# A change to a kernel

A Trainium2 kernel in Tile for eight cores. Each change is traced through the code before it is run; then its result is given, and at the end why.

## The inputs

From the reference program:

~~~python
kernel_name = 'mk_prb_d1_jaxref_r4_c99b77'
~~~

The reference program's inputs, by name, type and shape, before any split over the cores:

~~~text
L0_attn_hidden_states: bfloat16 [4, 2048, 256]
L0_attn_Wq: bfloat16 [256, 256]
L0_attn_bq: bfloat16 [256]
L0_attn_Wk: bfloat16 [256, 256]
L0_attn_bk: bfloat16 [256]
L0_attn_Wv: bfloat16 [256, 256]
L0_attn_bv: bfloat16 [256]
L0_attn_Wo: bfloat16 [256, 256]
L0_attn_bo: bfloat16 [256]
L0_ffn_wg: bfloat16 [256, 16]
L0_ffn_bg: bfloat16 [16]
L0_ffn_w1: bfloat16 [16, 256, 64]
L0_ffn_b1: bfloat16 [16, 64]
L0_ffn_w2: bfloat16 [16, 64, 256]
L0_ffn_b2: bfloat16 [16, 256]
L0_ffn_gamma: bfloat16 [256]
L0_ffn_beta: bfloat16 [256]
~~~

## The kernel

This version passes the check below.

~~~python
import numpy as np
import ml_dtypes
import concourse.bass as bass
from concourse import mybir
BF = mybir.dt.bfloat16
F32 = mybir.dt.float32
F32R = mybir.dt.float32r
I32 = mybir.dt.int32
A = mybir.ActivationFunctionType
OP = mybir.AluOpType
AX = mybir.AxisListType
ET = mybir.EngineType
ALPHA = 3.6
L_LO, L_HI = 1e-30, 1e30
QBS = [(0, 512, range(4)), (512, 256, range(4)), (768, 256, (0, 1)), (768, 128, (2, 3)), (896, 128, (2, 3))]
WIDTH = 1536
def input_shard_spec():
    return {"L0_attn_hidden_states": (("core_a", "core_b"), None, None)}
def _table():
    r = np.arange(128)
    ident = np.eye(128)
    blk = (r[:, None] // 32 == r[None, :] // 32)
    cmask = (r[None, :] == 32 * (r[:, None] // 32) + 16)
    g16 = (r[:, None] % 16 == r[None, :] % 16)
    tri = r[:, None] < r[None, :]
    col16 = (r % 32 == 16)[:, None]
    return np.concatenate([ident, blk, cmask, col16, g16, tri], axis=1).astype(ml_dtypes.bfloat16)
def kernel(tc, ins, outs):
    from contextlib import ExitStack
    with ExitStack() as st:
        st.enter_context(tc.manual_schedule(engines={ET.PE, ET.Activation, ET.DVE, ET.Pool}))
        _body(tc, ins, outs, st)
def _body(tc, ins, outs, st):
    from contextlib import ExitStack
    nc = tc.nc
    names = ["hidden_states", "Wq", "bq", "Wk", "bk", "Wv", "bv", "Wo", "bo"]
    x, Wq, bq, Wk, bk, Wv, bv, Wo, bo = [ins["L0_attn_" + n] for n in names]
    wg, bg, w1, b1, w2, b2, gamma, beta = [
        ins["L0_ffn_" + n] for n in ["wg", "bg", "w1", "b1", "w2", "b2", "gamma", "beta"]]
    out = outs[0]
    GROUPS = [list(range(8))]
    V, S, G, P, Y = nc.vector, nc.scalar, nc.gpsimd, nc.tensor, nc.sync
    tab = nc.inline_tensor(_table(), name="const_tab")
    halves = nc.inline_tensor(np.repeat(np.arange(8) % 2, 128).reshape(8, 128, 1).astype(np.float32), name="half_tab")
    cp = st.enter_context(tc.tile_pool(name="const", bufs=1))
    pm = st.enter_context(tc.psum_pool(name="pm", bufs=1, reuse_waits="tile"))
    qtmp = st.enter_context(tc.tile_pool(name="qtmp", bufs=2, reuse_waits="tile"))
    ph = st.enter_context(tc.tile_pool(name="phase", bufs=1, reuse_waits="tile"))
    pre = ExitStack()
    wp = pre.enter_context(tc.tile_pool(name="wp", bufs=1))
    cols = [0]
    def mm(o, l, r, start, stop, **k):
        cols[0] += r.free_size() * r.partition_size() // 128
        P.matmul(o, lhsT=l, rhs=r, start=start, stop=stop, **k)
    def tr(o, i, idn):
        cols[0] += 128
        P.transpose(o, i, idn)
    pid = nc.sync.partition_id()
    half = nc.sync.snap(pid % 2)
    other = nc.sync.snap(1 - half)
    x_sb = cp.tile([128, 2, 8, 256], BF, name="x_sb")
    xs = x_sb[:].rearrange("p o t d -> p (o t) d")
    xv = x.rearrange("b (h p t) d -> (b h) p t d", h=2, p=128)
    def xload(o, t0):
        hv = half if o == 0 else other
        Y.dma_start(out=x_sb[:, o, t0:t0 + 4], in_=xv[bass.ds(hv, 1)][:, :, t0:t0 + 4, :].rearrange("o p t d -> p (o t) d"))
    consts = cp.tile([128, 641], BF, name="consts")
    wn = {nm: (cp if nm == "o" else wp).tile([128, 2, 256], BF, name="wn_" + nm) for nm in "kqvo"}
    def wload(nm, w, eng):
        eng.dma_start(out=wn[nm][:], in_=w.rearrange("(c p) d -> p c d", p=128))
    w1_bf = wp.tile([128, 2, 16, 64], BF, name="w1_bf")
    S.dma_start(out=consts[:, 0:385], in_=tab[:, 0:385])
    xload(0, 0)
    wload("k", Wk, S)
    wload("q", Wq, S)
    xload(0, 4)
    rows = wp.tile([1, 512], BF, name="rows")
    Y.dma_start(out=rows[:, 0:256], in_=bq.rearrange("(o n) -> o n", o=1))
    wload("v", Wv, Y)
    b1_row = wp.tile([1, 1024], BF, name="b1_row")
    for c in range(2):
        Y.dma_start(out=w1_bf[:, c], in_=w1[:, c * 128:(c + 1) * 128, :].rearrange("e p f -> p e f"))
    xload(1, 0)
    xload(1, 4)
    Y.dma_start(out=b1_row[:], in_=b1.rearrange("(o e) f -> o (e f)", o=1))
    wload("o", Wo, Y)
    Y.dma_start(out=consts[:, 385:641], in_=tab[:, 385:641])
    h_sb = cp.tile([128, 1], F32, name="h_sb")
    Y.dma_start(out=h_sb[:], in_=halves[bass.ds(pid, 1)].rearrange("o p k -> p (o k)"))
    wg_sb = cp.tile([128, 2, 16], BF, name="wg_sb")
    Y.dma_start(out=wg_sb[:], in_=wg.rearrange("(c p) e -> p c e", p=128))
    bv_row = cp.tile([1, 256], BF, name="bv_row")
    Y.dma_start(out=bv_row[:], in_=bv.rearrange("(o n) -> o n", o=1))
    def bcast(ap1d, n, name):
        t = cp.tile([128, n], BF, name=name)
        Y.dma_start(out=t[:], in_=ap1d[:].partition_broadcast(128))
        return t
    bg_b = bcast(bg, 16, "bg_b")
    w2_sb = cp.tile([128, 8, 256], BF, name="w2_sb")
    Y.dma_start(out=w2_sb[:], in_=w2.rearrange("(c two) f d -> (two f) c d", two=2))
    b2_sb = cp.tile([16, 256], BF, name="b2_sb")
    Y.dma_start(out=b2_sb[:], in_=b2[:, :])
    bo_b = bcast(bo, 256, "bo_b")
    ga_b = bcast(gamma, 256, "ga_b")
    be_b = bcast(beta, 256, "be_b")
    ident, blk, cmask = consts[:, 0:128], consts[:, 128:256], consts[:, 256:384]
    g16, tri = consts[:, 385:513], consts[:, 513:641]
    WkT = cp.tile([128, 2, 4, 4, 32], F32R, name="WkT", tag="WkT")
    WqT = cp.tile([128, 2, 4, 4, 32], F32R, name="WqT", tag="WqT")
    WvT = cp.tile([128, 2, 256], F32R, name="WvT")
    WoT = cp.tile([128, 2, 256], BF, name="WoT")
    xn = cp.tile([128, 8, 256], F32R, name="xn")
    xnT = cp.tile([128, 2, 2048], F32R, name="xnT", tag="big")
    v_aug = cp.tile([128, 16, 16, 32], BF, name="v_aug")
    k_aug = [cp.tile([128, 2048], F32R, name=f"k_aug{g}") for g in range(4)]
    q_aug = [cp.tile([128, 1024], F32R, name=f"q_aug{g}") for g in range(4)]
    hT = cp.tile([128, 8, 1024], BF, name="hT")
    kap = cp.tile([128, 4], F32, name="kap")
    bd = cp.tile([128, 4, 128], BF, name="bd")
    cb = cp.tile([128, 4], F32, name="cb")
    bq_pad = cp.tile([128, 4], F32, name="bq_pad")
    b1_sb = cp.tile([128, 8], F32, name="b1_sb")
    col16 = cp.tile([128, 1], F32, name="col16")
    identr = cp.tile([128, 128], F32R, name="identr")
    identf = cp.tile([128, 128], F32, name="identf")
    st6 = cp.tile([128, 16, 6], F32, name="st6")
    mv = cp.tile([128, 16, 2], F32, name="mv")
    rstd = cp.tile([128, 16], F32, name="rstd")
    nmr = cp.tile([128, 16], F32, name="nmr")
    eps = cp.tile([128, 1], F32, name="eps")
    mhalf = cp.tile([128, 4], F32, name="mhalf")
    okall = cp.tile([128, 8, 16], F32, name="okall")
    V.memset(okall[:], 1.0)
    okl = cp.tile([128, 5], F32, name="okl")
    lcp = cp.tile([128, 8, 16], F32, name="lcp")
    w1_sb = wp.tile([128, 2, 1024], F32R, name="w1_sb")
    sq = wp.tile([128, 2, 2, 512], BF, name="sq")
    onec = wp.tile([128, 1], BF, name="onec")
    def misc(dt=F32, n=512):
        return pm.tile([128, n], dt, name="mi", tag="mi")
    def bank2():
        return pm.tile([128, 512], F32, name="av", tag="av")
    def kproj_mm(g, tch, ps):
        for c in range(2):
            mm(ps, WkT[:, c, g].rearrange("p h i -> p (h i)"), xnT[:, c, tch * 512:(tch + 1) * 512], c == 0, c == 1)
    def kproj_ev(g, tch, ps):
        V.tensor_scalar(k_aug[g][:, tch * 512:(tch + 1) * 512], ps, col16[:, 0:1], None, OP.add)
    def qproj_a(g, qh, ps):
        for c in range(2):
            mm(ps, WqT[:, c, g].rearrange("p h i -> p (h i)"), xnT[:, c, qh * 512:(qh + 1) * 512], c == 0, c == 1)
        qs = qproj_ev(g, ps)
        return qs, square(qs, G)
    def qproj_ev(g, ps):
        qs = qtmp.tile([128, 512], F32, name="qs")
        V.tensor_scalar(qs[:], ps, bq_pad[:, g:g + 1], 0.25, OP.add, OP.mult)
        return qs
    def square(qs, eng):
        q2 = qtmp.tile([128, 512], BF, name="q2")
        eng.tensor_tensor(q2[:], qs[:], qs[:], OP.mult)
        return q2
    def qproj_b(g, qh, qs, q2, cps):
        mm(cps, bd[:, g, :], q2[:], True, True)
        V.scalar_tensor_tensor(q_aug[g][:, qh * 512:(qh + 1) * 512], cps, cb[:, g:g + 1], qs[:], OP.add, OP.add)
    with tc.psum_pool(name="pp", bufs=3, reuse_waits="tile") as pp:
        def duo(dt=F32):
            return pp.tile([128, 1024 if dt != BF else 2048], dt, name="duo", tag="duo")
        V.memset(eps[:], 1e-5)
        warm = wp.tile([128, 1], F32, name="warm")
        S.activation(warm[:], eps[:], A.Sqrt)
        zero = wp.tile([128, 512], BF, name="zero")
        V.memset(zero[:], 0.0)
        V.memset(WkT[:].bitcast(F32), 0.0)
        V.memset(WqT[:].bitcast(F32), 0.0)
        V.memset(onec[:], 1.0)
        V.memset(mhalf[:], -0.5)
        phalf = wp.tile([128, 4], F32, name="phalf")
        V.memset(phalf[:], 0.5)
        bqp = wp.tile([1, 4, 4, 32], BF, name="bqp")
        V.memset(bqp[:], 0.0)
        G.memset(v_aug[:, 0:2, :, 16:32], 1.0)
        G.memset(sq[:], 0.0)
        V.tensor_copy(identr[:], ident)
        V.tensor_copy(col16[:], consts[:, 384:385])
        def warmup(n, ps=None):
            ps = misc() if ps is None else ps
            for _ in range(n):
                mm(ps[:, 0:512], zero[:, 0:128], zero[:], True, True)
        def aggr(t):
            V.bn_aggr(mv[:, t, :], st6[:, t, :])
        def stats(t0, n):
            for t in range(t0, t0 + n):
                V.bn_stats(st6[:, t, :], xs[:, t, :])
                if t > t0:
                    aggr(t - 1)
            aggr(t0 + n - 1)
        def root_own(t0):
            S.activation(rstd[:, t0:t0 + 4], mv[:, t0:t0 + 4, 1], A.Sqrt, bias=eps[:, 0:1])
        def rn_other(t0):
            r4 = rstd[:, t0:t0 + 4]
            G.tensor_scalar(r4, mv[:, t0:t0 + 4, 1], 1e-5, None, OP.add)
            G.tensor_tensor(r4, r4, mhalf[:], OP.pow)
        def norm(eng, dst, t):
            if eng is S:
                S.activation(dst, xs[:, t, :], A.Identity, bias=nmr[:, t:t + 1], scale=rstd[:, t:t + 1])
            else:
                eng.tensor_scalar(dst, xs[:, t, :], mv[:, t, 0:1], rstd[:, t:t + 1], OP.subtract, OP.mult)
        def transp(t0, order):
            tps = [misc()[:].bitcast(F32R), bank2()[:].bitcast(F32R)]
            for j in order:
                for c in range(2):
                    tr(tps[c][:, j * 128:(j + 1) * 128], xn[:, t0 + j, c * 128:(c + 1) * 128], identr[:])
            return [(xnT[:, c, t0 * 128:t0 * 128 + 512], tps[c]) for c in range(2)]
        def wtrans(nm):
            ps = duo(BF)
            for dc in range(2):
                for fc in range(2):
                    tr(ps[:, dc * 256 + fc * 128:dc * 256 + (fc + 1) * 128], wn[nm][:, fc, dc * 128:(dc + 1) * 128], ident)
            src = ps[:, 0:512].rearrange("p (c f) -> p c f", c=2)
            if nm == "v":
                return WvT[:], src
            dst = (WkT if nm == "k" else WqT)[:].rearrange("p c g h i -> p c (g h) i")[:, :, :, 0:16]
            S.copy(dst, src.rearrange("p c (h i) -> p c h i", i=16))
        def expert_mm(ps, c8, qh):
            for c in range(2):
                mm(ps[:, qh * 512:(qh + 1) * 512], w1_sb[:, c, c8 * 128:(c8 + 1) * 128],
                   xnT[:, c, qh * 512:(qh + 1) * 512], c == 0, c == 1)
        def gelu(ps, c8):
            S.activation(hT[:, c8, :], ps[:], A.Gelu, bias=b1_sb[:, c8:c8 + 1])
        def expert_in(c8):
            ps = duo()
            for qh in range(2):
                expert_mm(ps, c8, qh)
            gelu(ps, c8)
        warmup(4)
        wtrans("k")
        wtrans("q")
        warmup(3)
        wv_copy = wtrans("v")
        for i, w in enumerate((WkT, WqT)):
            wv_ = w[:].rearrange("p c g h i -> p c (g h) i")[:, :, :, 0:16]
            G.tensor_tensor(sq[:, i].rearrange("p c (h i) -> p c h i", i=32)[:, :, :, 0:16], wv_, wv_, OP.mult)
        stats(0, 4)
        root_own(0)
        V.bn_stats(st6[:, 4, :], xs[:, 4, :])
        V.tensor_copy(bqp[:, :, :, 0:16], rows[:, 0:256].rearrange("o (g h i) -> o g h i", g=4, h=4))
        V.reciprocal(rstd[:, 0:4], rstd[:, 0:4])
        aggr(4)
        V.scalar_tensor_tensor(nmr[:, 0:4], mv[:, 0:4, 0], -1.0, rstd[:, 0:4], OP.mult, OP.mult)
        for c in range(2):
            G.tensor_copy(w1_sb[:, c], w1_bf[:, c].rearrange("p e f -> p (e f)"))
        norm(S, xn[:, 0], 0)
        norm(V, xn[:, 2], 2)
        norm(V, xn[:, 3], 3)
        norm(S, xn[:, 1], 1)
        S.copy(*wv_copy)
        warmup(3)
        kps = duo()
        for i in range(2):
            for g in range(4):
                for c in range(2):
                    mm(kps[:, i * 4 + g:i * 4 + g + 1], sq[:, i, c, g * 128:(g + 1) * 128], onec[:], c == 0, c == 1)
        for g in range(4):
            mm(kps[:, 16 + g:17 + g], bqp[:, g].rearrange("o h i -> o (h i)"), onec[0:1, :], True, True)
        warmup(3)
        halves_ = transp(0, (0, 2, 3, 1))
        stats(5, 3)
        root_own(4)
        for half_ in halves_:
            S.copy(*half_)
        S.activation(warm[:], eps[:], A.Gelu)
        t1 = wp.tile([128, 4], F32, name="t1")
        t2 = wp.tile([128, 4], BF, name="t2")
        V.tensor_copy(kap[:], kps[:, 0:4])
        V.tensor_copy(bq_pad[:], kps[:, 16:20])
        V.tensor_tensor(t1[:], bq_pad[:], bq_pad[:], OP.mult)
        V.reciprocal(rstd[:, 4:8], rstd[:, 4:8])
        norm(V, xn[:, 4], 4)
        norm(G, xn[:, 7], 7)
        V.tensor_tensor(t1[:], t1[:], kps[:, 4:8], OP.add)
        for t in range(5, 7):
            norm(V, xn[:, t], t)
        V.scalar_tensor_tensor(nmr[:, 4:8], mv[:, 4:8, 0], -1.0, rstd[:, 4:8], OP.mult, OP.mult)
        V.scalar_tensor_tensor(t2[:], t1[:], 0.0625, kap[:], OP.mult, OP.mult)
        vm, qk = duo(), duo()
        mps = vm[:, 512:1024]
        warmup(2, vm)
        qps = qk[:, 0:512]
        for c in range(2):
            mm(qps, WqT[:, c, 0].rearrange("p h i -> p (h i)"), xnT[:, c, 0:512], c == 0, c == 1)
        halves_ = transp(4, (0, 1, 3, 2))
        mm(mps[:, 0:4], blk, t2[:], True, True)
        for c8 in range(8):
            mm(mps[:, 8 + c8:9 + c8], b1_row[:, c8 * 128:(c8 + 1) * 128], onec[0:1, :], True, True)
        e0 = duo()
        expert_mm(e0, 0, 0)
        S.copy(*halves_[0])
        V.tensor_copy(*halves_[1])
        expert_mm(e0, 0, 1)
        V.tensor_copy(b1_sb[:], mps[:, 8:16])
        mu = wp.tile([128, 4], F32, name="mu")
        V.tensor_scalar(mu[:], mps[:, 0:4], 1e-12, None, OP.max)
        G.tensor_tensor(mu[:], mu[:], phalf[:], OP.pow)
        gelu(e0, 0)
        expert_in(1)
        qs = qproj_ev(0, qps)
        q2 = square(qs, V)
        expert_in(2)
        rmu = wp.tile([128, 4], F32, name="rmu")
        V.reciprocal(rmu[:], mu[:])
        V.tensor_scalar(cb[:], mu[:], col16[:, 0:1], -0.5 * ALPHA, OP.mult, OP.mult)
        V.scalar_tensor_tensor(rmu[:], rmu[:], -0.5 * ALPHA, kap[:], OP.mult, OP.mult)
        for g in range(4):
            V.tensor_scalar(bd[:, g, :], cmask, rmu[:, g:g + 1], None, OP.mult)
        xo = ph.tile([128, 8, 256], F32R, name="xo", tag="base")
        stats(8, 4)
        rn_other(8)
        for c8 in range(3, 8):
            expert_in(c8)
        ps = misc()
        qproj_b(0, 0, qs, q2, ps[:])
        ps = duo()[:, 0:512]
        kproj_mm(0, 0, ps)
        kproj_ev(0, 0, ps)
        for t0, vps in ((0, bank2()), (2, misc())):
            for j in range(2):
                for c in range(2):
                    mm(vps[:, j * 256:(j + 1) * 256], xnT[:, c, (t0 + j) * 128:(t0 + j + 1) * 128], WvT[:, c, :], c == 0, c == 1)
            V.tensor_copy(v_aug[:, t0:t0 + 2, :, 0:16], vps[:].rearrange("p (t h i) -> p t h i", t=2, i=16))
        for t in range(2, 16, 2):
            G.memset(v_aug[:, t:t + 2, :, 16:32], 1.0)
        G.tensor_copy(identf[:], ident)
    pre.close()
    pS = st.enter_context(tc.psum_pool(name="pS", bufs=2, reuse_waits="tile"))
    prb = st.enter_context(tc.tile_pool(name="prb", bufs=4, reuse_waits="tile"))
    osb = st.enter_context(tc.tile_pool(name="osb", bufs=2, reuse_waits="tile"))
    lp = st.enter_context(tc.tile_pool(name="late", bufs=1, reuse_waits="tile"))
    base = ph.tile([128, 8, 256], F32, name="base", tag="base")
    send = lp.tile([128, 8 * 256 + 16], BF, name="send")
    onq = lp.tile([128, 8, 256], BF, name="onq")
    G.memset(onq[:], 0.0)
    maskT = ph.tile([16, 1024], BF, name="maskT")
    def pack(qbs):
        banks = []
        for bi, (q0, w, gs) in enumerate(qbs):
            r = 512 // w
            for g in gs:
                for k0 in range(0, 16, r):
                    for h in range(4):
                        banks.append([(bi, g, k0 + j, h, j * w, w, q0) for j in range(r)])
        chunks = []
        for i in range(0, len(banks), WIDTH // 512):
            part_ = banks[i:i + WIDTH // 512]
            ch = [(u[:4] + (512 * n + u[4],) + u[5:], u[4]) for n, b_ in enumerate(part_) for u in b_]
            ch.sort(key=lambda e: (e[0][0], e[0][1], e[1]))
            chunks.append(([e[0] for e in ch], 512 * len(part_)))
        return chunks
    def normalise(q0, w, g, o):
        nt, t0 = w // 128, q0 // 128
        ps = misc(F32R)
        for t in range(nt):
            tr(ps[:, t * 128:(t + 1) * 128], o[:, t * 128:(t + 1) * 128], identr[:])
        pv = ps[:, 0:w].rearrange("p (t h i) -> p t h i", t=nt, h=4).bitcast(F32)
        lv = lcp[:, t0:t0 + nt, 4 * g:4 * g + 4]
        rl = osb.tile([128, 4, 4], F32, name="rl")
        V.tensor_scalar(lv, pv[:, :, :, 16], 1e-35, None, OP.max)
        V.reciprocal(rl[:, 0:nt], lv)
        dst = onq[:, t0:t0 + nt, g * 64:(g + 1) * 64].rearrange("p t (h i) -> p t h i", h=4)
        V.tensor_tensor(dst, pv[:, :, :, 0:16], rl[:, 0:nt].unsqueeze(3).to_broadcast([128, nt, 4, 16]), OP.mult)
        if q0 + w < 1024 or g < 3:
            within(okall[:, t0:t0 + nt, 4 * g:4 * g + 4], lv)
    def within(ok, lv):
        V.tensor_scalar(ok, lv, L_HI, None, OP.is_le)
        V.scalar_tensor_tensor(ok, lv, L_LO, ok, OP.is_ge, OP.mult)
    def attention(qbs, lanes, done):
        chunks = pack(qbs)
        av, left = {}, {}
        hist = []
        urgent, held, heavy = [], [], [False]
        quads = {}
        def collect(ch, p):
            for (bi, g, kt, h, c, w, q0) in ch[0]:
                quads.setdefault((bi, g, kt), []).append((h, p, c, w))
        def avs(i, drain=False):
            summed = 0
            for key in sorted(k for k in quads if len(quads[k]) == 4):
                bi, g, kt = key
                if (bi, g) not in av:
                    av[bi, g] = pm.tile([128, 512], F32, name="av", tag="av")
                    left[bi, g] = 16
                first, last = left[bi, g] == 16, left[bi, g] == 1
                for h, p, c, w in sorted(quads.pop(key), key=lambda e: e[0]):
                    mm(av[bi, g][32 * h:32 * h + 32, 0:w], v_aug[:, kt, 4 * g + h, :], p[:, c:c + w],
                       first, last, tile_position=(0, 32 * h))
                left[bi, g] -= 1
                summed += 1
                if last:
                    o = osb.tile([128, 512], F32R, name="o")
                    V.tensor_copy(o[:, 0:w], av[bi, g][:, 0:w])
                    urgent.append((i, bi, g, o))
                    if not drain:
                        state["quads"] = summed
                        return True
            state["quads"] = summed
        def step(i):
            if held:
                if next(held[0]) != "hold":
                    held.pop()
                return
            if urgent and urgent[0][0] < i:
                _, bi, g, o = urgent.pop(0)
                q0, w, _ = qbs[bi]
                normalise(q0, w, g, o)
                done(bi, g)
                return
            if i <= 20 or not (lanes[1] or lanes[0]):
                order = (0, 1)
            elif i % 2 and lanes[0]:
                order = (0, 1)
            elif state["heavy"]:
                order = () if i % 4 else (1,)
            else:
                order = (1, 0)
            for ln in order:
                while lanes[ln]:
                    try:
                        if next(lanes[ln][0]) == "hold":
                            held.append(lanes[ln][0])
                        return
                    except StopIteration:
                        lanes[ln].pop(0)
        spare = 0
        for i, ch in enumerate(chunks):
            s = pS.tile([128, WIDTH], F32, name="s")
            for n in (min(spare, 512), spare - 512):
                if n > 0:
                    mm(s[:, 0:n], w2_sb[:, 0, 0:128], w2_sb[:, 0:2].rearrange("p c d -> p (c d)")[:, 0:n], True, True)
            for (bi, g, kt, h, c, w, q0) in ch[0]:
                mm(s[:, c:c + w], k_aug[g][32 * h:32 * h + 32, kt * 128:(kt + 1) * 128],
                   q_aug[g][32 * h:32 * h + 32, q0:q0 + w], True, True, tile_position=(32 * h, 0))
            p = prb.tile([128, WIDTH], BF, name="p")
            S.activation(p[:, :ch[1]], s[:, :ch[1]], A.Exp)
            hist.append((ch, p))
            if len(hist) > 2:
                collect(*hist.pop(0))
            waits = avs(i)
            if i == 0 and lanes[0]:
                fill_v(4, bank2())
                continue
            if i == 1 and lanes[0]:
                step(i)
                fill_v(6, bank2())
                continue
            c0 = cols[0]
            step(i)
            heavy[0] = cols[0] - c0 >= 800
            spare = max(0, ((1024 if waits else 768) if i < 150 else 704) - cols[0] + c0)
        while hist:
            collect(*hist.pop(0))
        avs(len(chunks), True)
        while urgent or any(lanes):
            step(len(chunks) + 1)
    def fill_v(t0, ps=None):
        ps = misc() if ps is None else ps
        for j in range(2):
            for c in range(2):
                mm(ps[:, j * 256:(j + 1) * 256], xnT[:, c, (t0 + j) * 128:(t0 + j + 1) * 128], WvT[:, c, :], c == 0, c == 1)
        V.tensor_copy(v_aug[:, t0:t0 + 2, :, 0:16], ps[:].rearrange("p (t h i) -> p t h i", t=2, i=16))
    def fill_k(tch):
        ps = misc()
        kproj_mm(0, tch, ps[:])
        kproj_ev(0, tch, ps[:])
    def fill_x(t0, c):
        ps = misc(F32R)
        for j in range(4):
            tr(ps[:, j * 128:(j + 1) * 128], xo[:, t0 - 8 + j, c * 128:(c + 1) * 128], identr[:])
        V.tensor_copy(xnT[:, c, t0 * 128:t0 * 128 + 512], ps[:])
    def rest():
        def idle():
            pass
        query = prep_q(1, 0)
        def late():
            for t in range(8, 12):
                norm(V, xo[:, t - 8], t)
        def last():
            stats(12, 4)
            rn_other(12)
            for t in range(12, 16):
                norm(G, xo[:, t - 8], t)
            G.tensor_tensor(nmr[:, 8:16], mv[:, 8:16, 0], rstd[:, 8:16], OP.mult)
            G.tensor_scalar(nmr[:, 8:16], nmr[:, 8:16], -1.0, None, OP.mult)
        for f, *a in [(fill_k, 1), (late,), (last,), (fill_x, 8, 0), (fill_x, 8, 1), (idle,), (fill_k, 2), (idle,), (fill_v, 8),
                      (fill_x, 12, 0), (fill_x, 12, 1), (fill_k, 3), (fill_v, 10), (idle,), (next, query), (fill_v, 12),
                      (prep_k1,), (next, query), (fill_v, 14), (idle,)]:
            f(*a)
            yield
    def prep_k1():
        next(state["keys 1"])
    def prep_k(g):
        for tch in range(4):
            ps = misc()
            kproj_mm(g, tch, ps[:])
            kproj_ev(g, tch, ps[:])
            yield
    def prep_q(g, qh):
        ps = misc()
        qs, q2 = qproj_a(g, qh, ps[:])
        yield
        ps = misc()
        qproj_b(g, qh, qs, q2, ps[:])
        yield
    state = {"heavy": True}
    def gate():
        xT = ph.tile([128, 2, 2048], BF, name="xT", tag="base")
        for hf in range(2):
            for c in range(2):
                ps = misc(BF, 1024)
                for j in range(8):
                    tr(ps[:, j * 128:(j + 1) * 128], xs[:, hf * 8 + j, c * 128:(c + 1) * 128], ident)
                V.tensor_copy(xT[:, c, hf * 1024:(hf + 1) * 1024], ps[:])
                yield
        state["heavy"] = False
        lg = lp.tile([128, 16, 16], F32, name="lg")
        ps = misc()
        for t in range(16):
            for c in range(2):
                mm(ps[:, t * 16:(t + 1) * 16], xT[:, c, t * 128:(t + 1) * 128], wg_sb[:, c, :], c == 0, c == 1)
        ones = lp.tile([128, 128], BF, name="ones")
        V.memset(ones[:], 1.0)
        cs = lp.tile([128, 16], F32, name="cs")
        b3 = lambda a: a.unsqueeze(2).to_broadcast([128, 16, 16])
        e3 = lambda a: a.unsqueeze(1).to_broadcast([128, 16, 16])
        V.tensor_tensor(lg[:], ps[:, 0:256].rearrange("p (t e) -> p t e", e=16), b3(rstd[:]), OP.mult)
        yield
        ps = misc()
        for c in range(2):
            mm(ps[:, 0:16], ones[:], wg_sb[:, c, :], c == 0, c == 1)
        V.tensor_copy(cs[:], ps[:, 0:16])
        ex = lp.tile([128, 16, 16], F32, name="ex")
        V.tensor_tensor(ex[:], b3(nmr[:]), e3(cs[:]), OP.mult)
        yield
        V.tensor_tensor(lg[:], lg[:], ex[:], OP.add)
        V.tensor_tensor(lg[:], lg[:], e3(bg_b[:]), OP.add)
        m1 = lp.tile([128, 16], F32, name="m1")
        V.tensor_reduce(m1[:], lg[:], AX.X, OP.max)
        V.tensor_tensor(lg[:], lg[:], b3(m1[:]), OP.subtract)
        yield
        S.activation(ex[:], lg[:], A.Exp)
        yield
        V.tensor_reduce(m1[:], ex[:], AX.X, OP.add)
        V.reciprocal(m1[:], m1[:])
        V.tensor_tensor(ex[:], ex[:], b3(m1[:]), OP.mult)
        yield
        V.tensor_reduce(m1[:], ex[:], AX.X, OP.max)
        V.tensor_tensor(lg[:], ex[:], b3(m1[:]), OP.is_ge)
        yield
        V.scalar_tensor_tensor(lg[:], lg[:], -4.0, ex[:], OP.mult, OP.add)
        V.tensor_reduce(m1[:], lg[:], AX.X, OP.max)
        yield
        V.tensor_scalar(m1[:], m1[:], 0.0, None, OP.max)
        V.tensor_tensor(lg[:], ex[:], b3(m1[:]), OP.is_ge)
        V.tensor_tensor(ex[:], ex[:], lg[:], OP.mult)
        yield
        allm = cp.tile([128, 8, 128], F32, name="allm")
        mine = lp.tile([128, 128], F32, name="mine")
        V.tensor_copy(mine[:], ex[:, 0:8, :].rearrange("p t e -> p (t e)"))
        with tc.collective(replica_groups=GROUPS, shared_outs=[allm[:]], sems=1) as cc:
            inc = cc.remote_dma_broadcast_einops(allm[:], mine[:], remote_sem=cc.sems[0], repeat="R p f -> S p R f")
            cc.wait_inc(cc.sems[0], inc, acquire=[allm[:]])
        state["ex"], state["allm"] = ex, allm
        yield
    def denominators():
        allm, ex = state["allm"], state["ex"]
        dn = lp.tile([128, 2, 128], F32, name="dn")
        for par in range(2):
            V.tensor_tensor(dn[:, par], allm[:, par], allm[:, par + 2], OP.add)
            V.tensor_tensor(dn[:, par], dn[:, par], allm[:, par + 4], OP.add)
            V.tensor_tensor(dn[:, par], dn[:, par], allm[:, par + 6], OP.add)
            yield
        V.tensor_scalar(dn[:], dn[:], 1e-6, None, OP.add)
        V.reciprocal(dn[:, 0], dn[:, 0])
        yield
        V.reciprocal(dn[:, 1], dn[:, 1])
        h1 = lp.tile([128, 1], F32, name="h1")
        V.tensor_scalar(h1[:], h_sb[:], -1.0, 1.0, OP.mult, OP.add)
        yield
        rd = lp.tile([128, 2, 128], F32, name="rd")
        V.tensor_scalar(rd[:, 0], dn[:, 0], h1[:, 0:1], None, OP.mult)
        V.scalar_tensor_tensor(rd[:, 0], dn[:, 1], h_sb[:, 0:1], rd[:, 0], OP.mult, OP.add)
        V.tensor_scalar(rd[:, 1], dn[:, 1], h1[:, 0:1], None, OP.mult)
        V.scalar_tensor_tensor(rd[:, 1], dn[:, 0], h_sb[:, 0:1], rd[:, 1], OP.mult, OP.add)
        exf = ex[:].rearrange("p (o t) e -> p o (t e)", o=2)
        V.scalar_tensor_tensor(rd[:], exf, 4.0, rd[:], OP.mult, OP.mult)
        state["rd"] = rd
        yield
    def select():
        rd = state["rd"]
        RT = lp.tile([128, 256], F32, name="RT")
        ps = misc()
        for o in range(2):
            tr(ps[:, o * 128:(o + 1) * 128], rd[:, o], identf[:])
        V.tensor_copy(RT[:], ps[:, 0:256])
        cand = lp.tile([128, 1], I32, name="cand")
        V.memset(cand[:], 1 << 30)
        cnt = lp.tile([128, 1], BF, name="cnt")
        kb = lp.tile([128, 1], I32, name="kb")
        junk = lp.tile([128, 256], BF, name="junk")
        for bit in range(30, -1, -1):
            V.tensor_scalar(junk[:], RT[:], cand[:].bitcast(F32)[:, 0:1], None, OP.is_ge, OP.add, accum_out=cnt[:])
            yield
            ps = misc()
            mm(ps[:, 0:1], g16, cnt[:], True, True)
            V.tensor_scalar(kb[:], ps[:, 0:1], 1023.5, float(1 << bit), OP.is_lt, OP.mult)
            V.scalar_tensor_tensor(cand[:], cand[:], (1 << bit) >> 1, kb[:], OP.bitwise_or, OP.bitwise_xor)
        T = cand
        Tf = T[:].bitcast(F32)[:, 0:1]
        gtT = lp.tile([128, 256], BF, name="gtT")
        eqT = lp.tile([128, 256], BF, name="eqT")
        cg = lp.tile([128, 1], F32, name="cg")
        ce = lp.tile([128, 1], F32, name="ce")
        V.tensor_scalar(gtT[:], RT[:], Tf, None, OP.is_gt, OP.add, accum_out=cg[:])
        V.tensor_scalar(eqT[:], RT[:], Tf, None, OP.is_equal)
        V.tensor_reduce(ce[:], eqT[:, 128:256], AX.X, OP.add)
        V.tensor_tensor(ce[:], ce[:], h_sb[:], OP.mult)
        yield
        bc = lp.tile([128, 2, 128], BF, name="bc")
        V.tensor_copy(bc[:, 0], cg[:].to_broadcast([128, 128]))
        V.tensor_copy(bc[:, 1], ce[:].to_broadcast([128, 128]))
        ge = lp.tile([128, 2, 8, 16], BF, name="ge")
        ps = misc(BF, 1024)
        tr(ps[:, 0:128], gtT[:, 0:128], ident)
        tr(ps[:, 128:256], eqT[:, 0:128], ident)
        V.tensor_copy(ge[:].rearrange("p a t e -> p (a t e)"), ps[:, 0:256])
        yield
        ps = misc()
        mm(ps[:, 0:16], bc[:, 0], g16[:, 0:16], True, False)
        mm(ps[:, 0:16], bc[:, 1], g16[:, 0:16], False, False)
        for t in range(8):
            mm(ps[:, 0:16], tri, ge[:, 1, t], False, t == 7)
        lim = lp.tile([128, 16], F32, name="lim")
        V.tensor_scalar(lim[:], ps[:, 0:16], -1.0, 1024.0, OP.mult, OP.add)
        cum = lp.tile([128, 8, 16], F32, name="cum")
        V.memset(cum[:, 0], 0.0)
        for t in range(7):
            V.tensor_tensor(cum[:, t + 1], cum[:, t], ge[:, 1, t], OP.add)
            if t == 3:
                yield
        yield
        V.tensor_tensor(cum[:], cum[:], lim[:].unsqueeze(1).to_broadcast([128, 8, 16]), OP.is_lt)
        V.tensor_tensor(cum[:], cum[:], ge[:, 1], OP.mult)
        mk = lp.tile([128, 8, 16], BF, name="mk")
        V.tensor_tensor(mk[:], cum[:], ge[:, 0], OP.add)
        yield
        ps = misc(BF, 1024)
        for t in range(8):
            tr(ps[0:16, t * 128:(t + 1) * 128], mk[:, t, :], ident)
        V.tensor_copy(maskT[:], ps[0:16, :])
        md = nc.dram_tensor("mask_rows", [16, 1024], BF)
        Y.dma_start(out=md[:, :], in_=maskT[:])
        mb = cp.tile([128, 8, 1024], BF, name="mb", tag="big")
        for two in range(2):
            src = md[:, :].rearrange("(c two) t -> two c t", two=2)[two]
            Y.dma_start(out=mb[two * 64:(two + 1) * 64], in_=src.partition_broadcast(64))
        state["mb"] = mb
        for _ in range(6):
            yield
    one1 = lp.tile([1, 1], BF, name="one1")
    G.memset(one1[:], 1.0)
    bo2 = lp.tile([128, 256], F32, name="bo2")
    def ffn():
        ps = misc(BF, 1024)
        for dc in range(2):
            for fc in range(2):
                tr(ps[:, dc * 256 + fc * 128:dc * 256 + (fc + 1) * 128], wn["o"][:, fc, dc * 128:(dc + 1) * 128], ident)
        V.tensor_copy(WoT[:], ps[:, 0:512].rearrange("p (c f) -> p c f", c=2))
        yield
        bvr = lp.tile([128, 2, 128], BF, name="bvr")
        ps = misc()
        for c in range(2):
            mm(ps[:, c:c + 1], bv_row[:, c * 128:(c + 1) * 128], one1[:], True, True)
        for c in range(2):
            V.tensor_copy(bvr[:, c], ps[:, c:c + 1].to_broadcast([128, 128]))
        yield
        ps = misc()
        for c in range(2):
            mm(ps[:, 0:256], bvr[:, c], WoT[:, c, :], c == 0, c == 1)
        V.tensor_tensor(bo2[:], ps[:, 0:256], bo_b[:], OP.add)
        V.tensor_tensor(bo2[:], bo2[:], be_b[:], OP.add)
        xr = [cp.tile([128, 4, 256], F32, name=f"xr{w}", tag=w) for w in ("WkT", "WqT")]
        for t in range(8):
            G.tensor_tensor(xr[t // 4][:, t % 4], xs[:, t, :], bo2[:], OP.add)
        yield
        mb = state["mb"]
        mv2 = lp.tile([128, 8, 2], F32, name="mv2")
        def mask(t):
            h = hT[:, :, t * 128:(t + 1) * 128]
            V.tensor_tensor(h, h, mb[:, :, t * 128:(t + 1) * 128], OP.mult)
        mask(0)
        yield
        for t in range(8):
            if state["quads"] < 2:
                yield
            ps = misc()
            for c8 in range(8):
                if c8 == 4:
                    if t < 7:
                        mask(t + 1)
                    yield "hold"
                mm(ps[:, 0:256], hT[:, c8, t * 128:(t + 1) * 128], w2_sb[:, c8, :], c8 == 0, False)
            mm(ps[:, 0:256], maskT[:, t * 128:(t + 1) * 128], b2_sb[:], False, True)
            V.tensor_tensor(base[:, t], ps[:, 0:256], xn[:, t, :], OP.add)
            s6 = osb.tile([128, 6], F32, name="s6")
            V.bn_stats(s6[:], base[:, t])
            V.bn_aggr(mv2[:, t], s6[:])
            yield
        ve = lp.tile([128, 8], F32, name="ve")
        V.tensor_scalar(ve[:], mv2[:, :, 1], 1e-5, None, OP.add)
        yi = lp.tile([128, 8], I32, name="yi")
        V.tensor_scalar(yi[:], ve[:].bitcast(I32), 1, None, OP.logical_shift_right)
        V.tensor_scalar(yi[:], yi[:], -1.0, float(0x5f3759df), OP.mult, OP.add)
        y = yi[:].bitcast(F32)
        tt = lp.tile([128, 8], F32, name="tt")
        yield
        for n in range(4):
            V.tensor_tensor(tt[:], y, y, OP.mult)
            V.tensor_tensor(tt[:], tt[:], ve[:], OP.mult)
            V.tensor_scalar(tt[:], tt[:], -0.5, 1.5, OP.mult, OP.add)
            V.tensor_tensor(y, y, tt[:], OP.mult)
            if n % 2:
                yield
        state["ln"] = mv2, y, xr
        yield
    def finish_base(t):
        mv2, y, xr = state["ln"]
        V.scalar_tensor_tensor(base[:, t], base[:, t], mv2[:, t, 0:1], ga_b[:], OP.subtract, OP.mult)
        V.scalar_tensor_tensor(base[:, t], base[:, t], y[:, t:t + 1], xr[t // 4][:, t % 4], OP.mult, OP.add)
    def project(t, src_add, dst, chunks, first=True):
        ps = misc(BF, 1024)
        onT = osb.tile([128, 256], BF, name="onT")
        lo, n = chunks[0][0], len(chunks)
        for c, _, _ in chunks:
            tr(ps[:, c * 128:(c + 1) * 128], onq[:, t, c * 128:(c + 1) * 128], ident)
        V.tensor_copy(onT[:, lo * 128:(lo + n) * 128], ps[:, lo * 128:(lo + n) * 128])
        if first:
            finish_base(t)
        yield
        ps = misc()
        for i, (c, r0, r1) in enumerate(chunks):
            mm(ps[:, 0:256], onT[r0:r1, c * 128:(c + 1) * 128], WoT[r0:r1, c, :], i == 0, i == n - 1)
        V.tensor_tensor(dst, ps[:, 0:256], src_add, OP.add)
        yield
    ov = out.rearrange("b (h p t) d -> p (b h) t d", h=2, p=128)
    ALL = [(0, 0, 128), (1, 0, 128)]
    FIRST3 = [(0, 0, 128), (1, 0, 64)]
    def exchange(t0, nt, every):
        n = nt * 256
        with tc.collective(replica_groups=GROUPS, shared_outs=[every], sems=1) as cc:
            inc = cc.remote_dma_broadcast_einops(every, send[:, t0 * 256:t0 * 256 + n], remote_sem=cc.sems[0], repeat="R p f -> S p R f")
            cc.wait_inc(cc.sems[0], inc, acquire=[every])
        if nt == 1:
            Y.dma_start(out=ov[:, :, t0, :], in_=every)
            return
        for r in range(8):
            Y.dma_start(out=ov[:, r, t0:t0 + nt, :], in_=every[:, r].rearrange("p (t d) -> p t d", d=256))
    def block_out(bi):
        q0, w, _ = QBS[bi]
        t0, nt = q0 // 128, w // 128
        for t in range(t0, t0 + nt):
            yield from project(t, base[:, t], send[:, t * 256:(t + 1) * 256], ALL)
        if bi == 0:
            every = cp.tile([128, 8, nt * 256], BF, name="every0", tag="big")[:]
        elif bi == 3:
            every = state["ev"][0]
        else:
            ev2 = cp.tile([128, 2, 8 * 512], BF, name="ev2", tag="big")
            state["ev"] = [ev2[:, 1, o:o + 2048].rearrange("p (r d) -> p r d", r=8) for o in (0, 2048)]
            every = ev2[:, 0].rearrange("p (r f) -> p r f", r=8)
        exchange(t0, nt, every)
        yield
    okone = lp.tile([128, 1], BF, name="okone")
    G.memset(okone[:], 1.0)
    not16 = lp.tile([128, 1], F32, name="not16")
    G.tensor_scalar(not16[:], col16[:], -1.0, 1.0, OP.mult, OP.add)
    part = lp.tile([128, 256], F32, name="part")
    def partial_out():
        V.tensor_reduce(okl[:, 4:5], okall[:].rearrange("p t h -> p (t h)"), AX.X, OP.min)
        yield from project(7, base[:, 7], part[:], FIRST3)
    okm = lp.tile([128, 1], F32, name="okm")
    def blend(a, b, at):
        for n, _ in enumerate(b):
            yield
            if n in at:
                next(a)
                yield
    def queries(qh, gs):
        a, b = [prep_q(g, qh) for g in gs]
        for it in (a, b, a, b):
            next(it)
            yield
    state["keys 1"] = prep_k(1)
    lead = [rest(), state["keys 1"]] + [blend(prep_q(g, 0), prep_k(g), (0, 2)) for g in (2, 3)] + [queries(1, (0, 1)), queries(1, (2, 3))]
    lanes = [lead, [gate(), denominators(), select(), ffn()]]
    def done(bi, g):
        if g == 3 and bi in (0, 1, 3):
            lanes[1].append(block_out(bi))
        if g == 2 and bi == 4:
            lanes[0].append(partial_out())
    attention(QBS, lanes, done)
    ps = pS.tile([128, WIDTH * 2], BF, name="s", tag="s")
    onT = osb.tile([128, 256], BF, name="onT")
    tr(ps[:, 0:128], onq[:, 7, 128:256], ident)
    within(okl[:, 0:4], lcp[:, 7, 12:16])
    V.tensor_copy(onT[:, 0:128], ps[:, 0:128])
    V.tensor_reduce(okm[:], okl[:], AX.X, OP.min)
    ps = pS.tile([128, WIDTH], F32, name="s", tag="s")
    mm(ps[:, 0:256], onT[64:128, 0:128], WoT[64:128, 1, :], True, True)
    V.tensor_tensor(send[:, 7 * 256:8 * 256], ps[:, 0:256], part[:], OP.add)
    oks = lp.tile([128, 8], F32, name="oks")
    every = state["ev"][1]
    HALF = [slice(0, 64), slice(64, 128)]
    with tc.collective(replica_groups=GROUPS, shared_outs=[every, oks[:]], sems=3) as cc:
        ok_inc = cc.remote_dma_broadcast_einops(oks[:].unsqueeze(2), okm[:], remote_sem=cc.sems[2], repeat="R p f -> S p R f")
        incs = [cc.remote_dma_broadcast_einops(every[hp], send[hp, 7 * 256:8 * 256], remote_sem=cc.sems[n], repeat="R p f -> S p R f")
                for n, hp in enumerate(HALF)]
        cc.wait_inc(cc.sems[2], ok_inc, acquire=[oks[:]])
        for n, hp in enumerate(HALF):
            cc.wait_inc(cc.sems[n], incs[n], acquire=[every[hp]])
    for hp in HALF:
        Y.dma_start(out=ov[hp, :, 7, :], in_=every[hp])
    okp = lp.tile([128, 1], BF, name="okp")
    V.tensor_reduce(okm[:], oks[:], AX.X, OP.min)
    V.tensor_copy(okp[:], okm[:])
    ps = misc()
    mm(ps[0:1, 0:1], okp[:], okone[:], True, True)
    bad = lp.tile([1, 1], I32, name="bad")
    V.tensor_scalar(bad[:], ps[0:1, 0:1], 127.5, None, OP.is_lt)
    flag = nc.values_load(bad[0:1, 0:1], min_val=0, max_val=1)
    with tc.If(flag > 0):
        for g in range(4):
            V.tensor_scalar(q_aug[g][:], q_aug[g][:], not16[:, 0:1], None, OP.mult)
        for g in range(4):
            for t in range(8):
                mx = osb.tile([128, 2, 4], F32, name="mx")
                for h in range(4):
                    for kh in range(2):
                        sp = pS.tile([128, WIDTH], F32, name="s", tag="s")
                        for k in range(2):
                            mm(sp[:, k * 512:(k + 1) * 512], q_aug[g][32 * h:32 * h + 32, t * 128:(t + 1) * 128],
                               k_aug[g][32 * h:32 * h + 32, kh * 1024 + k * 512:kh * 1024 + (k + 1) * 512], True, True,
                               tile_position=(32 * h, 0))
                        V.tensor_reduce(mx[:, kh, h:h + 1], sp[:, 0:1024], AX.X, OP.max)
                mneg = osb.tile([128, 4, 32], F32, name="mneg")
                V.memset(mneg[:], 0.0)
                V.tensor_tensor(mx[:, 0], mx[:, 0], mx[:, 1], OP.max)
                V.tensor_scalar(mneg[:, :, 16], mx[:, 0], -1.0, None, OP.mult)
                ps = misc()
                tr(ps[:, 0:128], mneg[:].rearrange("p h i -> p (h i)"), identf[:])
                qt = q_aug[g][:, t * 128:(t + 1) * 128]
                V.tensor_tensor(qt, qt, ps[:, 0:128], OP.add)
        attention(QBS, [[], []], lambda bi, g: None)
        for t in range(8):
            for _ in project(t, base[:, t], send[:, t * 256:(t + 1) * 256], ALL, False):
                pass
        for t in range(0, 8, 4):
            exchange(t, 4, cp.tile([128, 8, 1024], BF, name=f"again{t}", tag="big")[:])
~~~

## The check

Each version is built for the chip and then run in the instruction-level simulator with its race detector on. The run must end, and the outputs must be finite and agree with the reference within bounds. A version can fail by a data race, a semaphore race, a deadlock, NaN or inf, wrong values, a read of memory that it has not written, or a refusal by the build. The simulator fills memory that was never written with NaN and refuses most reads of bytes that still belong to an earlier tile. Tile gives a tile its slot at its first write; tiles of one tag take their slots in the order in which the code first writes them, while other ready work may be reordered; a deadlock over slots is found when the kernel is built.

## Change 1, to the kernel above

~~~diff
--- before.py
+++ after.py
@@ -375,7 +375,7 @@
         chunks = pack(qbs)
         av, left = {}, {}
         hist = []
-        urgent, held, heavy = [], [], [False]
+        urgent, held, heavy, rested = [], [], [False], [0]
         quads = {}
         def collect(ch, p):
             for (bi, g, kt, h, c, w, q0) in ch[0]:
@@ -411,6 +411,9 @@
                 q0, w, _ = qbs[bi]
                 normalise(q0, w, g, o)
                 done(bi, g)
+                rested[0] = i + 1 if 20 < i < 84 else 0
+                return
+            if rested[0] == i:
                 return
             if i <= 20 or not (lanes[1] or lanes[0]):
                 order = (0, 1)
@@ -420,6 +423,8 @@
                 order = () if i % 4 else (1,)
             else:
                 order = (1, 0)
+            if state["heavy"] and order == (1,) and i >= 40:
+                rested[0] = i + 1
             for ln in order:
                 while lanes[ln]:
                     try:
~~~

### Trace

1. Hunk 1 adds the Python list `rested = [0]` in `attention`. Hunk 2, in `step`, sets `rested[0]` to `i + 1` after a `normalise` when `20 < i < 84`, else to 0, and returns early when `rested[0] == i`. Hunk 3 sets `rested[0] = i + 1` before a lane trip if `state["heavy"]`, `order == (1,)` and `i >= 40`. No tile, bank, semaphore or shape is named; what moves is the place in code where lane pieces are issued.

2. Chunk geometry from `pack`, three banks per chunk: block 0 has 64 banks per g, so g0 is chunks 0..21, g1 21..42, g2 42..63, g3 64..85. Block 1 starts at bank 256 (chunk 85), with g1 at chunk 96, g2 at 106. Block 4 starts at bank 480 (chunk 160). There are 512 banks and 171 chunks. Scores of chunk i are issued before `step(i)`, so an operand must come from a step below i.

3. Are the first trips altered? i=0 runs `fill_v` and continues. Steps 1..20 hold `rested[0] == 0`, and no normalise occurs, so the 20 pieces of `rest()` run as before, among them keys 1 piece 0 at 17 and the query pieces at 15 and 18.

4. Is k_aug[1] late? Pieces 1 and 2 run at 21 and 23. g0 ends in chunk 21, collected at 23 by `if len(hist) > 2`, and normalised at 24; `rested` becomes 25. Step 25 is skipped, 26 has order `()`, so piece 3 moves to 27. It is needed from bank 112, chunk 37. In time.

5. Is g2 late? `blend` with `(0, 2)` gives K0, Qa, K1, K2, Qb, K3 at 29, 31, 33, 35, 37, 39. Chunk 42 needs K0 and Qb; K3 is first needed at bank 176, chunk 58. Every write precedes its read.

6. Middle trips, where the rests bunch: gate runs at 28, 32, 36, 40. At 40 `rested` becomes 41 and 41 is skipped. 43 issues g3 K0. At 44 gate's fifth call sets heavy False, but `rested` was already 45. At 45 g1 (ended chunk 42, collected 44) is urgent and tested first, so normalise runs and `rested` becomes 46; 46 is skipped. Then g3 Qa 47, K1 49, K2 51, Qb 53, K3 55, against chunk 64.

7. Queries for the second half: 57, 59, 61, 63 for g0 and g1; 65, then urgent 66 and rest 67, then 69, 71, 73 for g2 and g3. Needed at chunks 85, 96, 106 and 117. At most two qs and two q2 are open, which `qtmp` with `bufs=2` holds.

8. Does a rest break a held matmul group? `ffn` yields "hold" with a `mi` bank open. `if held:` comes before both urgent and the new return, so the group resumes on the next step. Nothing else takes the single `mi` slot.

9. Can `partial_out` reach `mv2, y, xr = state["ln"]` before ffn sets it? Lane 1: gate calls 6..13 at 48..62, denominators at 64, 68..74, and select's 42 yields at 75..119, with urgents at 88, 98 and 109. ffn starts at 121: four calls, then two or three for each of eight tiles, with urgents at 131, 141 and 152, then four tail calls; "ln" exists by about 158 at worst. Block 4 g2 ends in chunk 165, is collected at 167 and normalised at 168, so `partial_out` starts at 169. It closes by about eleven steps.

10. Tag order: in "big", xnT's last read is step 73 and mb's first write comes near 114; every0 and ev2 still follow through lane 1 in order. In "base", xo is read last at 11, xT is written from 28 and read last at 44, and base comes in ffn. WkT and WqT are read last by 73 at the latest, before xr near 123. No order flips.

11. Spare matmuls: a skipped step has zero columns, so `spare` is 768, or 1024 with waits; n stays at most 512 into one bank of `s`, overwritten by `start=True` scores. The Trainium skill's PSUM page says a first matmul clears the bits and overwrites, so no filler sum survives.

12. Can the final `while urgent or any(lanes)` spin? It steps at 172; rests end before 84 apart from heavy ones, and heavy is False from 44. The recovery call has empty lanes, so the return at i=0 drops nothing.

13. Weighing: only bounded delays were found. The riskiest access is `state["ln"]` at step 169, closed by ffn's tail near 158; the lead lane's tightest is g2's Qb at 37 against chunk 42. The forecast is a pass.

Verdict before the run: it passes the check (chance of passing: 95 in 100).

### Result

The version passed the check.

## Why change 1 passed

A near version read memory that it had not written, or went out of bounds:

~~~text
concourse.bass_interp.WorkerFailure: Worker process crashed during simulation: 1 (exit code 1), 2 (exit code 1), 3 (exit code 1), 4 (exit code 1), 5 (exit code 1), 6 (exit code 1), 7 (exit code 1), 8 (exit code 1)
Worker 1 raised RuntimeError: Attempt to read data for sbuf tensor q_aug2_167 (id: 37) accessed memory that's uninitialized
(The other workers' errors are in this exception's `raised`, and on stderr.)
~~~

From that version to this one:

~~~diff
--- before.py
+++ after.py
@@ -424,5 +424,5 @@
             else:
                 order = (1, 0)
-            if state["heavy"] and order == (1,):
+            if state["heavy"] and order == (1,) and i >= 40:
                 rested[0] = i + 1
             for ln in order:
~~~

The change only moves when lane pieces are issued. Among the operands whose pieces it moves, the tightest case is `q_aug[2]`. The rule comes from the code: scores of chunk i are issued before `step(i)`, so an operand must be written by a step below i.

Head group 2 starts at bank 128, in chunk 42. In the passing version the last keys-1 piece runs at step 27 and the g2 `blend` issues K0, Qa, K1, K2, Qb, K3 at 29, 31, 33, 35, 37, 39. Qb contains `qproj_b`, the writer of `q_aug[2]`, five steps ahead of chunk 42.

Steps 29, 33 and 37 survive because of `and i >= 40`. The heavy gate pieces at 28, 32 and 36 set no rest; only those at 40 and 44 do.

Without that term, steps 29, 33, 37 and 41 are skipped. K0 moves to 31, Qa to 35, K1 to 39 and K2 to 43. Step 45 goes to `normalise` and 46 rests, so Qb comes at 47, after chunk 42 has asked for it. The message names exactly this tensor: `q_aug2_167` "accessed memory that's uninitialized". Keys K0 were already written, which fits queries being named.

In the passing version the g3 pieces, from 43 to 55, still precede chunk 64.

On a chip. No chip run of this version is shown, and a pass in the simulator leaves that open.

The trace in hindsight. The forecast was right. Step 5 decided it: Qb at 37 against chunk 42, and step 6 added that the rests set by gate pieces begin only at 40.

Step 10 is false in "xnT's last read is step 73": `qproj_a` is the reader, and its last call is g3's at 69; 71 and 73 run `qproj_b`, which reads `bd` and `q2`. The order before `mb` near 114 still holds.

Step 9's "about 158 at worst" recounts to 155: 32 `ffn` calls from 121, with 131, 141 and 152 taken by `normalise`. The margin to 169 is therefore 14, not "about eleven steps".

Step 13 called `state["ln"]` the riskiest; the near run shows `q_aug[2]` was. Its "the lead lane's tightest is g2's Qb" holds only among the pieces that the change moves: g1's second query piece, unmoved at step 18, is read by chunk 21. No step rested on left-out lines.

To carry over. When a change makes an issue schedule skip turns, recount the step of each producer piece against the first chunk whose operands it writes, including the turns lost to every condition that sets the skip.
